# A change to a kernel

A Trainium2 kernel in Tile for eight cores. Each change is traced through the code before it is run; then its result is given, and at the end why.

## The inputs

From the reference program:

~~~python
kernel_name = 'mk_prb_d1_jaxref_r8_3da866'
~~~

The reference program's inputs, by name, type and shape, before any split over the cores:

~~~text
L0_attn_x: bfloat16 [16, 256, 128]
L0_attn_in_proj_w: bfloat16 [4, 384, 128]
L0_attn_in_proj_b: bfloat16 [4, 384]
L0_attn_out_proj_w: bfloat16 [4, 128, 128]
L0_attn_out_proj_b: bfloat16 [4, 128]
L0_attn_ffn1_w: bfloat16 [4, 512, 128]
L0_attn_ffn1_b: bfloat16 [4, 512]
L0_attn_ffn2_w: bfloat16 [4, 128, 512]
L0_attn_ffn2_b: bfloat16 [4, 128]
L0_attn_ln1_w: bfloat16 [4, 128]
L0_attn_ln1_b: bfloat16 [4, 128]
L0_attn_ln2_w: bfloat16 [4, 128]
L0_attn_ln2_b: bfloat16 [4, 128]
L0_attn_final_w: bfloat16 [128]
L0_attn_final_b: bfloat16 [128]
L0_ffn_router_prob: bfloat16 [4, 256, 4]
L0_ffn_norm_w: bfloat16 [128]
L0_ffn_norm_b: bfloat16 [128]
L0_ffn_q_w: bfloat16 [128, 128]
L0_ffn_q_b: bfloat16 [128]
L0_ffn_k_w: bfloat16 [128, 128]
L0_ffn_k_b: bfloat16 [128]
L0_ffn_v_w: bfloat16 [128, 128]
L0_ffn_v_b: bfloat16 [128]
L0_ffn_o_w: bfloat16 [128, 128]
L0_ffn_o_b: bfloat16 [128]
~~~

## The kernel

This version passes the check below. Lines that stand in the diff are not repeated here, as marked.

~~~python
import numpy as np
import ml_dtypes
from concourse import mybir
from concourse.mybir import ActivationFunctionType as AF
from concourse.mybir import AluOpType as ALU
BF = mybir.dt.bfloat16
F32 = mybir.dt.float32
AX = mybir.AxisListType.X
L, D, H, T, NB = 4, 128, 16, 256, 2
EPS = 1e-5
BIG = 1.0e30
def input_shard_spec():
    return {"L0_attn_x": (("core_a", "core_b", "hbm"), None, None)}
def _bf(a):
    return np.asarray(a, np.float32).astype(ml_dtypes.bfloat16)
def _constants():
    c = {}
    p = np.arange(128)
    c["ident"] = np.eye(128)
    km = np.zeros((128, 4, 256))
    for j in range(4):
        km[(p // 8) % 4 == j, j, :] = 1.0
    c["kmask"] = km
    sl = np.zeros((128, 128))
# ... lines 25 to 35 stand in the diff
            hi = _bf(v).astype(np.float64)
            mid = _bf(v - hi).astype(np.float64)
            lo = _bf(v - hi - mid).astype(np.float64)
            for r, part in enumerate((hi, mid, lo)):
                sr[32 * g + r, j] = part
                lc[32 * g + 4 + r, j] = part
            lc[32 * g + j, j] = 1.0
        for j in range(2):
            lcf[32 * g + j, j] = 1.0
    ml = np.zeros((128, 4, 128))
    mlt = np.zeros((128, 4, 128))
    idr = np.zeros((128, 4, 32))
    n = np.arange(128)
    for l in range(32):
        idr[p % 32 == l, :, l] = 1.0
# ... lines 51 to 57 stand in the diff
        a2 = a.reshape(128, -1)
        out[n] = (off, a.shape[1:])
        off += a2.shape[1]
        parts.append(_bf(a2))
    return np.ascontiguousarray(np.concatenate(parts, 1)), out
def kernel(tc, ins, outs):
    nc = tc.nc
    I = {k[3:]: v[tuple(slice(None) for _ in v.shape)] for k, v in ins.items()}
    out = outs[0][:, :, :]
    V, S, G, P, SY = nc.vector, nc.scalar, nc.gpsimd, nc.tensor, nc.sync
    carr, cofs = _constants()
    ctab = nc.inline_tensor(carr, name="ctab")
    c32 = np.zeros((128, 130), np.float32)
    c32[:, :128] = np.eye(128)
    for j in range(2):
# ... lines 73 to 98 stand in the diff
            if len(shp) == 2:
                v = v.rearrange("p (a b) -> p a b", a=shp[0])
            return v
# ... lines 102 to 399 stand in the diff
                    for kb in range(2):
                        P.matmul(pov[:, qb, h, :], pf[kb][:, h, 128 * qb:128 * qb + 128], vaf[2 * b + kb][:, h, :], start=(kb == 0), stop=(kb == 1))
            rc = sm.tile([128, 2, 8, 1], F32, tag="rcf", name="rcf")
# ... lines 403 to 415 stand in the diff
                m = 128 >> e
# ... lines 417 to 444 stand in the diff
~~~

## The check

Each version is built for the chip and then run in the instruction-level simulator with its race detector on. The run must end, and the outputs must be finite and agree with the reference within bounds. A version can fail by a data race, a semaphore race, a deadlock, NaN or inf, wrong values, a read of memory that it has not written, or a refusal by the build. The simulator fills memory that was never written with NaN and refuses most reads of bytes that still belong to an earlier tile. Tile gives a tile its slot at its first write; tiles of one tag take their slots in the order in which the code first writes them, while other ready work may be reordered; a deadlock over slots is found when the kernel is built.

## Change 1, to the kernel above

~~~diff
--- before.py
+++ after.py
@@ -25,11 +25,9 @@
     sr = np.zeros((128, 4, 256))
     lc = np.zeros((128, 4, 256))
     lcf = np.zeros((128, 2, 128))
-    m4 = np.zeros((128, 128))
     k = np.arange(256)
     for g in range(4):
         sl[32 * g:32 * g + 3] = 1.0
-        m4[:, 32 * g + 4:32 * g + 7] = 1.0
         for j in range(4):
             slope = np.float64(2.0 ** (-0.5 * (4 * g + j + 1)))
             v = (np.float32(slope) * k).astype(np.float64)
@@ -51,7 +49,7 @@
         for cc in range(4):
             ml[p % 32 == l, cc, :] = np.where(n < 32 * cc + l, -BIG, 0.0)
             mlt[p % 32 == l, cc, :] = np.where(n > 32 * cc + l, -BIG, 0.0)
-    c.update(sl=sl, sr=sr, lc=lc, lcf=lcf, m4=m4, ml=ml, mlt=mlt, idr=idr)
+    c.update(sl=sl, sr=sr, lc=lc, lcf=lcf, ml=ml, mlt=mlt, idr=idr)
     out, off = {}, 0
     parts = []
     for n, a in c.items():
@@ -67,32 +65,85 @@
     V, S, G, P, SY = nc.vector, nc.scalar, nc.gpsimd, nc.tensor, nc.sync
     carr, cofs = _constants()
     ctab = nc.inline_tensor(carr, name="ctab")
-    c32 = np.zeros((128, 130), np.float32)
-    c32[:, :128] = np.eye(128)
+    csel = np.zeros((128, 2), np.float32)
     for j in range(2):
-        c32[(np.arange(128) // 16) % 2 == j, 128 + j] = 1.0
-    ctab32 = nc.inline_tensor(c32, name="ctab32")
+        csel[(np.arange(128) // 16) % 2 == j, j] = 1.0
+    ctab32 = nc.inline_tensor(csel, name="ctab32")
     from contextlib import ExitStack
+    import heapq
     with ExitStack() as es:
         con = es.enter_context(tc.sbuf_pool(name="con", bufs=1))
         wk = es.enter_context(tc.sbuf_pool(name="wk", bufs=2))
-        sm = es.enter_context(tc.sbuf_pool(name="sm", bufs=4))
-        pb = es.enter_context(tc.sbuf_pool(name="pb", bufs=2))
+        sm = es.enter_context(tc.sbuf_pool(name="sm", bufs=3))
+        pb = es.enter_context(tc.sbuf_pool(name="pb", bufs=1))
         ps = es.enter_context(tc.psum_pool(name="ps", bufs=3))
         pt_ = es.enter_context(tc.psum_pool(name="pt", bufs=3))
-        pm = es.enter_context(tc.psum_pool(name="pm", bufs=2))
+        pm = es.enter_context(tc.psum_pool(name="pm", bufs=1))
         def stile():
             return ps.tile([128, 512], F32, tag="s", name="s")
-        def ttile():
-            return pt_.tile([128, 512], F32, tag="t", name="t")
-        def mis(dt=F32):
-            return pm.tile([128, 512 if dt == F32 else 1024], dt, tag="mis", name="mis")
+        def ttile(dt=F32):
+            return pt_.tile([128, 512 if dt == F32 else 1024], dt, tag="t", name="t")
+        def mis(b, dt=F32):
+            return pm.tile([128, 512 if dt == F32 else 1024], dt, tag=f"mis{b}", name="mis")
         xin = con.tile([128, 4, 128], BF, name="xin")
+        ct = con.tile([128, carr.shape[1]], BF, name="ct")
+        vrow = con.tile([128, 128], BF, name="vrow")
+        wnat = [con.tile([128, 12, 128], BF, name=f"wnat{l}") for l in range(L)]
+        wfn = con.tile([128, 4, 128], BF, name="wfn")
+        ct32 = con.tile([128, 2], F32, name="ct32")
+        bc = con.tile([128, 12, 128], BF, name="bc")
+        nA = cofs["sl"][0]
+        V.memset(vrow[:], 0.0)
+        rows, n = {}, 0
+        vec = []
+        for nm, ap in (
+            ("ln1w", I["attn_ln1_w"]), ("ln1b", I["attn_ln1_b"]),
+            ("bi", I["attn_in_proj_b"].rearrange("l (c d) -> (l c) d", d=128)),
+            ("nw", I["ffn_norm_w"].rearrange("(o d) -> o d", o=1)),
+            ("nb", I["ffn_norm_b"].rearrange("(o d) -> o d", o=1)),
+            ("qb", I["ffn_q_b"].rearrange("(o d) -> o d", o=1)),
+            ("ln2w", I["attn_ln2_w"]), ("ln2b", I["attn_ln2_b"]),
+            ("b1", I["attn_ffn1_b"].rearrange("l (c d) -> (l c) d", d=128)),
+        ):
+            rows[nm] = n
+            vec.append((n, ap))
+            n += ap.shape[0]
+        def vload(eng, i):
+            r, ap = vec[i]
+            eng.dma_start(out=vrow[r:r + ap.shape[0], :], in_=ap)
+        def wload(eng, l, part):
+            w = wnat[l]
+            if part == 0:
+                eng.dma_start(out=w[:, 0:3, :], in_=I["attn_in_proj_w"][l].rearrange("(c o) d -> o c d", o=128))
+            elif part == 1:
+                eng.dma_start(out=w[:, 3, :], in_=I["attn_out_proj_w"][l])
+            elif part == 2:
+                eng.dma_start(out=w[:, 4:8, :], in_=I["attn_ffn1_w"][l].rearrange("(c o) d -> o c d", o=128))
+            else:
+                eng.dma_start(out=w[:, 8:12, :], in_=I["attn_ffn2_w"][l].rearrange("o (c d) -> o c d", d=128))
         SY.dma_start(out=xin[:], in_=I["attn_x"].rearrange("b (q p) d -> p (b q) d", p=128))
-        ct = con.tile([128, carr.shape[1]], BF, name="ct")
-        S.dma_start(out=ct[:], in_=ctab[:])
-        ct32 = con.tile([128, 130], F32, name="ct32")
-        S.dma_start(out=ct32[:], in_=ctab32[:])
+        S.dma_start(out=ct[:, 0:nA], in_=ctab[:, 0:nA])
+        wload(SY, 0, 0)
+        vload(S, 0)
+        vload(S, 1)
+        vload(S, 2)
+        for i in range(3, 9):
+            vload(G, i)
+        SY.dma_start(out=wfn[:, 0, :], in_=I["ffn_q_w"])
+        SY.dma_start(out=wfn[:, 1, :], in_=I["ffn_k_w"])
+        S.dma_start(out=ct[:, nA:], in_=ctab[:, nA:])
+        G.dma_start(out=ct32[:], in_=ctab32[:])
+        SY.dma_start(out=wfn[:, 2, :], in_=I["ffn_v_w"])
+        SY.dma_start(out=wfn[:, 3, :], in_=I["ffn_o_w"])
+        for part in (1, 2, 3):
+            wload(SY, 0, part)
+        for i, nm in ((8, "ffn_v_b"), (9, "ffn_o_b"), (10, "attn_final_w"), (11, "attn_final_b")):
+            G.dma_start(out=bc[:, i, :], in_=I[nm].rearrange("(o d) -> o d", o=1).broadcast_to([128, 128]))
+        G.dma_start(out=bc[:, 0:4, :], in_=I["attn_out_proj_b"].unsqueeze(0).broadcast_to([128, 4, 128]))
+        G.dma_start(out=bc[:, 4:8, :], in_=I["attn_ffn2_b"].unsqueeze(0).broadcast_to([128, 4, 128]))
+        for l in range(1, L):
+            for part in range(4):
+                wload(SY, l, part)
         def C(n):
             o, shp = cofs[n]
             v = ct[:, o:o + int(np.prod(shp))]
@@ -102,298 +153,285 @@
         ident = C("ident")
         nhalf = con.tile([128, 4], F32, name="nhalf")
         V.memset(nhalf[:], -0.5)
-        rows = {}
-        vrow = con.tile([128, 128], BF, name="vrow")
-        V.memset(vrow[:], 0.0)
-        n = 0
-        for nm, ap in (
-            ("bi", I["attn_in_proj_b"].rearrange("l (c d) -> (l c) d", d=128)),
-            ("b1", I["attn_ffn1_b"].rearrange("l (c d) -> (l c) d", d=128)),
-            ("ln1w", I["attn_ln1_w"]), ("ln1b", I["attn_ln1_b"]),
-            ("ln2w", I["attn_ln2_w"]), ("ln2b", I["attn_ln2_b"]),
-            ("nw", I["ffn_norm_w"].rearrange("(o d) -> o d", o=1)),
-            ("nb", I["ffn_norm_b"].rearrange("(o d) -> o d", o=1)),
-            ("qb", I["ffn_q_b"].rearrange("(o d) -> o d", o=1)),
-            ("kb", I["ffn_k_b"].rearrange("(o d) -> o d", o=1)),
-        ):
-            r = ap.shape[0]
-            SY.dma_start(out=vrow[n:n + r, :], in_=ap)
-            rows[nm] = n
-            n += r
-        vps = mis(BF)
-        P.transpose(vps[:, :128], vrow[:], ident)
+        m4 = [con.tile([128, 128], BF, name=f"m4_{i}") for i in range(4)]
+        m4f = [con.tile([128, 128], BF, name=f"m4f_{i}") for i in range(4)]
+        va = [con.tile([128, 16, 9], BF, name=f"va{i}") for i in range(4)]
+        vaf = [con.tile([128, 8, 17], BF, name=f"vaf{i}") for i in range(4)]
+        xfT = con.tile([128, 2, 256], BF, name="xfT")
+        oTf = [con.tile([128, 256], BF, name=f"oTf{b}") for b in range(NB)]
+        for i in range(4):
+            V.memset(m4[i][:], 0.0)
+            V.memset(m4[i][:].rearrange("p (g c) -> p g c", g=4)[:, :, 4:7], 1.0)
+            V.memset(va[i][:], 1.0)
+        for i in range(4):
+            V.memset(m4f[i][:], 0.0)
+            V.memset(vaf[i][:], 1.0)
+        V.memset(xfT[:], 0.0)
+        for b in range(NB):
+            V.memset(oTf[b][:], 0.0)
         vcol = con.tile([128, 128], F32, name="vcol")
-        V.tensor_copy(vcol[:], vps[:, :128])
         def col(nm, i=0):
             return vcol[:, rows[nm] + i:rows[nm] + i + 1]
         qs8 = float(8 ** -0.5)
         bqs = con.tile([128, 4], F32, name="bqs")
-        for l in range(L):
-            V.tensor_scalar(bqs[:, l:l + 1], col("bi", 3 * l), qs8, None, ALU.mult)
-        bc = con.tile([128, 16, 128], BF, name="bc")
-        G.dma_start(out=bc[:, 0:4, :], in_=I["attn_in_proj_b"][:, 256:384].unsqueeze(0).broadcast_to([128, 4, 128]))
-        G.dma_start(out=bc[:, 4:8, :], in_=I["attn_out_proj_b"].unsqueeze(0).broadcast_to([128, 4, 128]))
-        G.dma_start(out=bc[:, 8:12, :], in_=I["attn_ffn2_b"].unsqueeze(0).broadcast_to([128, 4, 128]))
-        for i, nm in enumerate(("ffn_v_b", "ffn_o_b", "attn_final_w", "attn_final_b")):
-            G.dma_start(out=bc[:, 12 + i, :], in_=I[nm].rearrange("(o d) -> o d", o=1).broadcast_to([128, 128]))
-        wnat = []
-        for l in range(L):
-            w = con.tile([128, 12, 128], BF, name=f"wnat{l}")
-            SY.dma_start(out=w[:, 0:3, :], in_=I["attn_in_proj_w"][l].rearrange("(c o) d -> o c d", o=128))
-            SY.dma_start(out=w[:, 3, :], in_=I["attn_out_proj_w"][l])
-            SY.dma_start(out=w[:, 4:8, :], in_=I["attn_ffn1_w"][l].rearrange("(c o) d -> o c d", o=128))
-            SY.dma_start(out=w[:, 8:12, :], in_=I["attn_ffn2_w"][l].rearrange("o (c d) -> o c d", d=128))
-            wnat.append(w)
-        wfn = con.tile([128, 4, 128], BF, name="wfn")
-        for i, nm in enumerate(("q", "k", "v", "o")):
-            SY.dma_start(out=wfn[:, i, :], in_=I[f"ffn_{nm}_w"])
-        wT = []
-        def prep_weights(l):
+        bcx = con.tile([128, 4, 128], F32, name="bcx")
+        wT = {}
+        def vec_setup():
+            vps = ttile(BF)
+            P.transpose(vps[:, :128], vrow[:], ident)
+            V.tensor_copy(vcol[:], vps[:, :128])
+            for l in range(L):
+                V.tensor_scalar(bqs[:, l:l + 1], col("bi", 3 * l), qs8, None, ALU.mult)
+        def prep_qkv(l):
             t = con.tile([128, 12, 128], BF, name=f"wT{l}")
+            wT[l] = t
             tv = t[:].rearrange("p a b -> p (a b)")
-            for c0 in (0, 6):
-                pt = mis(BF)
-                for c in range(6):
-                    P.transpose(pt[:, c * 128:(c + 1) * 128], wnat[l][:, c0 + c, :], ident)
-                S.copy(tv[:, c0 * 128:(c0 + 6) * 128], pt[:, 0:768])
-            wT.append(t)
-        m4 = [con.tile([128, 128], BF, name=f"m4_{i}") for i in range(4)]
-        m4f = [con.tile([128, 128], BF, name=f"m4f_{i}") for i in range(4)]
-        va = [con.tile([128, 16, 9], BF, name=f"va{i}") for i in range(4)]
-        vaf = [con.tile([128, 8, 17], BF, name=f"vaf{i}") for i in range(4)]
-        for i in range(4):
-            G.tensor_copy(m4[i][:], C("m4"))
-            G.memset(m4f[i][:], 0.0)
-            G.memset(va[i][:], 1.0)
-            G.memset(vaf[i][:], 1.0)
-        def stats(src, nb):
-            st = sm.tile([128, nb, 6], F32, tag=f"st{nb}", name="st")
-            mv = sm.tile([128, nb, 2], F32, tag=f"mv{nb}", name="mv")
-            rs = sm.tile([128, nb], F32, tag=f"rs{nb}", name="rs")
-            for i in range(nb):
+            pt = ttile(BF)
+            for c in range(3):
+                P.transpose(pt[:, c * 128:(c + 1) * 128], wnat[l][:, c, :], ident)
+            S.copy(tv[:, 0:384], pt[:, 0:384])
+        def prep_rest(l):
+            t = wT[l]
+            tv = t[:].rearrange("p a b -> p (a b)")
+            pt = ttile(BF)
+            for c in range(3, 8):
+                P.transpose(pt[:, (c - 3) * 128:(c - 2) * 128], wnat[l][:, c, :], ident)
+            V.tensor_copy(tv[:, 384:1024], pt[:, 0:640])
+            pt = ttile(BF)
+            for c in range(8, 12):
+                P.transpose(pt[:, (c - 8) * 128:(c - 7) * 128], wnat[l][:, c, :], ident)
+            S.copy(tv[:, 1024:1536], pt[:, 0:512])
+            bvb = wk.tile([128, 128], BF, tag="bvb", name="bvb")
+            G.tensor_copy(bvb[:], col("bi", 3 * l + 2).broadcast_to([128, 128]))
+            pt = ttile()
+            P.matmul(pt[:, 0:128], bvb[:], t[:, 3, :], start=True, stop=True)
+            V.tensor_tensor(bcx[:, l, :], pt[:, 0:128], bc[:, l, :], ALU.add)
+        def stats(src, b):
+            st = sm.tile([128, 2, 6], F32, tag=f"st{b}", name="st")
+            mv = sm.tile([128, 2, 2], F32, tag=f"mv{b}", name="mv")
+            rs = sm.tile([128, 2], F32, tag=f"rs{b}", name="rs")
+            for i in range(2):
                 V.bn_stats(st[:, i, :], src[:, i, :])
-            for i in range(nb):
+            for i in range(2):
                 V.bn_aggr(mv[:, i, :], st[:, i, :])
-            V.tensor_scalar(rs[:], mv[:, :, 1], EPS, None, ALU.add)
-            G.tensor_tensor(rs[:], rs[:], nhalf[:, 0:nb], ALU.pow)
+            G.tensor_scalar(rs[:], mv[:, :, 1], EPS, None, ALU.add)
+            G.tensor_tensor(rs[:], rs[:], nhalf[:, 0:2], ALU.pow)
             return mv, rs
+        def norm_T(src, b, wcol, bcol, tag):
+            mv, rs = stats(src, b)
+            nmr = sm.tile([128, 2], F32, tag=f"nmr{b}", name="nmr")
+            V.tensor_scalar(nmr[:], mv[:, :, 0], -1.0, None, ALU.mult)
+            G.tensor_tensor(nmr[:], nmr[:], rs[:], ALU.mult)
+            xh = wk.tile([128, 2, 128], BF, tag=f"xh{b}", name="xh")
+            G.tensor_scalar(xh[:, 0, :], src[:, 0, :], rs[:, 0:1], nmr[:, 0:1], ALU.mult, ALU.add)
+            S.activation(xh[:, 1, :], src[:, 1, :], AF.Identity, bias=nmr[:, 1:2], scale=rs[:, 1:2])
+            pt = mis(b, BF)
+            for i in (1, 0):
+                P.transpose(pt[:, i * 128:(i + 1) * 128], xh[:, i, :], ident)
+            xT = wk.tile([128, 256], BF, tag=f"xT{b}", name="xT")
+            V.tensor_scalar(xT[:], pt[:, 0:256], wcol, bcol, ALU.mult, ALU.add)
+            return xT
         x = [con.tile([128, 2, 128], F32, name=f"x{b}") for b in range(NB)]
         base = [con.tile([128, 2, 128], F32, name=f"base{b}") for b in range(NB)]
-        xnf = [con.tile([128, 2, 128], F32, name=f"xnf{b}") for b in range(NB)]
-        for b in range(NB):
+        def input_norm(b):
             xi = xin[:, 2 * b:2 * b + 2, :]
-            mv, rs = stats(xi, 2)
+            mv, rs = stats(xi, b)
             for i in range(2):
                 V.tensor_scalar(x[b][:, i, :], xi[:, i, :], mv[:, i, 0:1], rs[:, i:i + 1], ALU.subtract, ALU.mult)
-        def layer(l):
+        def RG(g):
+            return slice(32 * g, 32 * g + 32)
+        def skew(tiles, dt):
+            n_ = len(tiles)
+            for i in range(n_ + 2):
+                for st in range(3):
+                    if 0 <= i - st < n_:
+                        tiles[i - st][st]()
+                yield dt
+        def layer(b, l):
             W = wT[l]
-            for b in range(NB):
-                mv, rs = stats(x[b], 2)
-                xh = wk.tile([128, 2, 128], BF, tag="xh", name="xh")
-                for i in range(2):
-                    G.tensor_scalar(xh[:, i, :], x[b][:, i, :], mv[:, i, 0:1], rs[:, i:i + 1], ALU.subtract, ALU.mult)
-                xb = wk.tile([128, 2, 128], F32, tag="xb", name="xb")
-                G.tensor_tensor(xb[:], x[b][:], bc[:, 4 + l, :].unsqueeze(1).broadcast_to([128, 2, 128]), ALU.add)
-                pt = mis(BF)
-                for i in range(2):
-                    P.transpose(pt[:, i * 128:(i + 1) * 128], xh[:, i, :], ident)
-                xT = wk.tile([128, 256], BF, tag="xT", name="xT")
-                V.tensor_scalar(xT[:], pt[:, 0:256], col("ln1w", l), col("ln1b", l), ALU.mult, ALU.add)
-                pq = mis()
-                P.matmul(pq[:, 0:256], W[:, 0, :], xT[:], start=True, stop=True)
-                P.matmul(pq[:, 256:512], W[:, 1, :], xT[:], start=True, stop=True)
-                kT = wk.tile([128, 256], BF, tag="kT", name="kT")
-                S.activation(kT[:], pq[:, 256:512], AF.Identity, bias=col("bi", 3 * l + 1))
-                qT = wk.tile([128, 256], BF, tag="qT", name="qT")
-                S.activation(qT[:], pq[:, 0:256], AF.Identity, bias=bqs[:, l:l + 1], scale=qs8)
-                kx = wk.tile([128, 4, 256], BF, tag="kx", name="kx")
-                V.tensor_tensor(kx[:], kT[:].unsqueeze(1).broadcast_to([128, 4, 256]), C("kmask"), ALU.mult)
-                pv = mis()
-                for i in range(2):
-                    P.matmul(pv[:, i * 128:(i + 1) * 128], xT[:, i * 128:(i + 1) * 128], W[:, 2, :], start=True, stop=True)
-                for i in range(2):
-                    V.tensor_tensor(
-                        va[2 * b + i][:, :, 0:8],
-                        pv[:, i * 128:(i + 1) * 128].rearrange("p (h d) -> p h d", h=16),
-                        bc[:, l, :].rearrange("p (h d) -> p h d", h=16), ALU.add)
-                sl, sr, lc, ml, mlt, idr = (C(n_) for n_ in ("sl", "sr", "lc", "ml", "mlt", "idr"))
-                def RG(g):
-                    return slice(32 * g, 32 * g + 32)
-                steps = []
-                def s_tile(qb, g, jj):
-                    r = RG(g)
-                    nj = 4 if qb == 0 else 2
-                    js = slice(nj * jj, nj * jj + nj)
-                    kw = 128 * (qb + 1)
-                    st_ = {}
-                    def main():
-                        st_["t"] = stile()
-                        o = st_["o"] = st_["t"][:].rearrange("p (j k) -> p j k", j=nj)
-                        P.matmul(o, qT[r, 128 * qb:128 * qb + 128], kx[r, js, 0:kw], start=True, stop=False, skip_group_check=True)
-                    def aux():
-                        P.matmul(st_["o"], sl[r, :], sr[r, js, 0:kw], start=False, stop=True, skip_group_check=True)
-                    def mask():
-                        for c in range(4):
-                            P.matmul(st_["o"][:, :, kw - 128 + 32 * c:kw - 96 + 32 * c], ml[r, c, :], idr[r, 0:nj, :], start=False, stop=True, skip_group_check=True)
-                        V.tensor_reduce(m4[2 * b + qb][:, 32 * g + nj * jj:32 * g + nj * jj + nj], st_["o"], AX, ALU.max, negate=True)
-                    return main, aux, mask
-                def t_tile(kb, g, jj):
-                    r = RG(g)
-                    nj = 2 if kb == 0 else 4
-                    q0 = 128 * kb
-                    qw = 256 - q0
-                    st_ = {}
-                    def main():
-                        st_["t"] = ttile()
-                        st_["o"] = st_["t"][:].rearrange("p (j q) -> p j q", j=nj)
-                        for j in range(nj):
-                            P.matmul(st_["o"][:, j, :], kx[r, nj * jj + j, q0:q0 + 128], qT[r, q0:256], start=(j == 0), stop=False, skip_group_check=True)
-                    def aux():
-                        for j in range(nj):
-                            P.matmul(st_["o"][:, j, :], lc[r, nj * jj + j, q0:q0 + 128], R[r, q0:256], start=False, stop=True, skip_group_check=True)
-                    def mask():
-                        for c in range(4):
-                            P.matmul(st_["o"][:, :, 32 * c:32 * c + 32], mlt[r, c, :], idr[r, 0:nj, :], start=False, stop=True, skip_group_check=True)
-                        pk = p0 if kb == 0 else p1
-                        S.activation(pk[:, 4 * g + nj * jj:4 * g + nj * jj + nj, :], st_["o"], AF.Exp)
-                    return main, aux, mask
-                def run(tiles):
-                    n_ = len(tiles)
-                    for i in range(n_ + 2):
-                        for st in range(3):
-                            if 0 <= i - st < n_:
-                                tiles[i - st][st]()
-                run([s_tile(0, g, 0) for g in range(4)] + [s_tile(1, g, jj) for jj in range(2) for g in range(4)])
-                pr = mis(BF)
-                for i in range(2):
-                    P.transpose(pr[:, i * 128:(i + 1) * 128], m4[2 * b + i][:], ident)
-                R = wk.tile([128, 256], BF, tag="R", name="R")
-                V.tensor_copy(R[:], pr[:, 0:256])
-                p0 = pb.tile([128, 16, 256], BF, tag="p0", name="p0")
-                p1 = pb.tile([128, 16, 128], BF, tag="p1", name="p1")
-                run([t_tile(0, g, jj) for jj in range(2) for g in range(4)] + [t_tile(1, g, 0) for g in range(4)])
-                po = mis()
-                pov = po[:, 0:288].rearrange("p (q h d) -> p q h d", q=2, h=16)
-                for h in range(16):
-                    P.matmul(pov[:, 0, h, :], p0[:, h, 0:128], va[2 * b][:, h, :], start=True, stop=True)
-                for h in range(16):
-                    P.matmul(pov[:, 1, h, :], p0[:, h, 128:256], va[2 * b][:, h, :], start=True, stop=False)
-                    P.matmul(pov[:, 1, h, :], p1[:, h, :], va[2 * b + 1][:, h, :], start=False, stop=True)
-                rc = sm.tile([128, 2, 16, 1], F32, tag="rc", name="rc")
-                V.reciprocal(rc[:], pov[:, :, :, 8:9])
-                on = wk.tile([128, 2, 16, 8], BF, tag="on", name="on")
-                V.tensor_tensor(on[:], pov[:, :, :, 0:8], rc[:].broadcast_to([128, 2, 16, 8]), ALU.mult)
-                pt = mis(BF)
-                for i in range(2):
-                    P.transpose(pt[:, i * 128:(i + 1) * 128], on[:, i, :, :].rearrange("p h d -> p (h d)"), ident)
-                oT = wk.tile([128, 256], BF, tag="oT", name="oT")
-                S.copy(oT[:], pt[:, 0:256])
-                pa = mis()
-                for i in range(2):
-                    P.matmul(pa[:, i * 128:(i + 1) * 128], oT[:, i * 128:(i + 1) * 128], W[:, 3, :], start=True, stop=True)
-                V.tensor_tensor(x[b][:], pa[:, 0:256].rearrange("p (a d) -> p a d", a=2), xb[:], ALU.add)
-            for b in range(NB):
-                mv, rs = stats(x[b], 2)
-                xh = wk.tile([128, 2, 128], BF, tag="xh", name="xh2")
-                for i in range(2):
-                    G.tensor_scalar(xh[:, i, :], x[b][:, i, :], mv[:, i, 0:1], rs[:, i:i + 1], ALU.subtract, ALU.mult)
-                xb = wk.tile([128, 2, 128], F32, tag="xb", name="xb2")
-                G.tensor_tensor(xb[:], x[b][:], bc[:, 8 + l, :].unsqueeze(1).broadcast_to([128, 2, 128]), ALU.add)
-                pt = mis(BF)
-                for i in range(2):
-                    P.transpose(pt[:, i * 128:(i + 1) * 128], xh[:, i, :], ident)
-                xT = wk.tile([128, 256], BF, tag="xT", name="xT2")
-                V.tensor_scalar(xT[:], pt[:, 0:256], col("ln2w", l), col("ln2b", l), ALU.mult, ALU.add)
-                hT = wk.tile([128, 4, 256], BF, tag="hT", name="hT")
+            xT = norm_T(x[b], b, col("ln1w", l), col("ln1b", l), "xT")
+            yield 2.2
+            xb = wk.tile([128, 2, 128], F32, tag=f"xb{b}", name="xb")
+            pq = mis(b)
+            P.matmul(pq[:, 256:512], W[:, 1, :], xT[:], start=True, stop=True)
+            P.matmul(pq[:, 0:256], W[:, 0, :], xT[:], start=True, stop=True)
+            kT = wk.tile([128, 256], BF, tag=f"kT{b}", name="kT")
+            S.copy(kT[:], pq[:, 256:512])
+            qT = wk.tile([128, 256], BF, tag=f"qT{b}", name="qT")
+            S.activation(qT[:], pq[:, 0:256], AF.Identity, bias=bqs[:, l:l + 1], scale=qs8)
+            kx = wk.tile([128, 4, 256], BF, tag=f"kx{b}", name="kx")
+            V.tensor_tensor(kx[:], kT[:].unsqueeze(1).broadcast_to([128, 4, 256]), C("kmask"), ALU.mult)
+            yield 1.8
+            sl, sr, lc, ml, mlt, idr = (C(n_) for n_ in ("sl", "sr", "lc", "ml", "mlt", "idr"))
+            def s_tile(qb, g, jj):
+                r = RG(g)
+                nj = 4 if qb == 0 else 2
+                js = slice(nj * jj, nj * jj + nj)
+                kw = 128 * (qb + 1)
+                st_ = {}
+                def main():
+                    st_["t"] = stile()
+                    o = st_["o"] = st_["t"][:].rearrange("p (j k) -> p j k", j=nj)
+                    P.matmul(o, qT[r, 128 * qb:128 * qb + 128], kx[r, js, 0:kw], start=True, stop=False, skip_group_check=True)
+                def aux():
+                    P.matmul(st_["o"], sl[r, :], sr[r, js, 0:kw], start=False, stop=True, skip_group_check=True)
+                def mask():
+                    for c in range(4):
+                        P.matmul(st_["o"][:, :, kw - 128 + 32 * c:kw - 96 + 32 * c], ml[r, c, :], idr[r, 0:nj, :], start=False, stop=True, skip_group_check=True)
+                    V.tensor_reduce(m4[2 * b + qb][:, 32 * g + nj * jj:32 * g + nj * jj + nj], st_["o"], AX, ALU.max, negate=True)
+                return main, aux, mask
+            def t_tile(kb, g, jj):
+                r = RG(g)
+                nj = 2 if kb == 0 else 4
+                q0 = 128 * kb
+                st_ = {}
+                def main():
+                    st_["t"] = ttile()
+                    st_["o"] = st_["t"][:].rearrange("p (j q) -> p j q", j=nj)
+                    for j in range(nj):
+                        P.matmul(st_["o"][:, j, :], kx[r, nj * jj + j, q0:q0 + 128], qT[r, q0:256], start=(j == 0), stop=False, skip_group_check=True)
+                def aux():
+                    for j in range(nj):
+                        P.matmul(st_["o"][:, j, :], lc[r, nj * jj + j, q0:q0 + 128], R[r, q0:256], start=False, stop=True, skip_group_check=True)
+                def mask():
+                    for c in range(4):
+                        P.matmul(st_["o"][:, :, 32 * c:32 * c + 32], mlt[r, c, :], idr[r, 0:nj, :], start=False, stop=True, skip_group_check=True)
+                    pk = p0 if kb == 0 else p1
+                    S.activation(pk[:, 4 * g + nj * jj:4 * g + nj * jj + nj, :], st_["o"], AF.Exp)
+                return main, aux, mask
+            st_ = [s_tile(0, g, 0) for g in range(4)] + [s_tile(1, g, jj) for jj in range(2) for g in range(4)]
+            for k_, dt in enumerate(skew(st_, 0.62)):
+                if k_ == 4:
+                    pv = mis(b)
+                    for i in range(2):
+                        P.matmul(pv[:, i * 128:(i + 1) * 128], xT[:, i * 128:(i + 1) * 128], W[:, 2, :], start=True, stop=True)
+                    for i in range(2):
+                        S.copy(va[2 * b + i][:, :, 0:8], pv[:, i * 128:(i + 1) * 128].rearrange("p (h d) -> p h d", h=16))
+                    G.tensor_tensor(xb[:], x[b][:], bcx[:, l, :].unsqueeze(1).broadcast_to([128, 2, 128]), ALU.add)
+                yield dt
+            pr = mis(b, BF)
+            for i in range(2):
+                P.transpose(pr[:, i * 128:(i + 1) * 128], m4[2 * b + i][:], ident)
+            R = wk.tile([128, 256], BF, tag=f"R{b}", name="R")
+            V.tensor_copy(R[:], pr[:, 0:256])
+            yield 0.8
+            p0 = pb.tile([128, 16, 256], BF, tag=f"p0{b}", name="p0")
+            p1 = pb.tile([128, 16, 128], BF, tag=f"p1{b}", name="p1")
+            yield from skew([t_tile(0, g, jj) for jj in range(2) for g in range(4)] + [t_tile(1, g, 0) for g in range(4)], 0.55)
+            po = mis(b)
+            pov = po[:, 0:288].rearrange("p (q h d) -> p q h d", q=2, h=16)
+            for h in range(16):
+                P.matmul(pov[:, 0, h, :], p0[:, h, 0:128], va[2 * b][:, h, :], start=True, stop=True)
+            for h in range(16):
+                P.matmul(pov[:, 1, h, :], p0[:, h, 128:256], va[2 * b][:, h, :], start=True, stop=False)
+                P.matmul(pov[:, 1, h, :], p1[:, h, :], va[2 * b + 1][:, h, :], start=False, stop=True)
+            rc = sm.tile([128, 2, 16, 1], F32, tag=f"rc{b}", name="rc")
+            V.reciprocal(rc[:], pov[:, :, :, 8:9])
+            on = wk.tile([128, 2, 16, 8], BF, tag=f"on{b}", name="on")
+            V.tensor_tensor(on[:], pov[:, :, :, 0:8], rc[:].broadcast_to([128, 2, 16, 8]), ALU.mult)
+            yield 1.3
+            pt = mis(b, BF)
+            for i in range(2):
+                P.transpose(pt[:, i * 128:(i + 1) * 128], on[:, i, :, :].rearrange("p h d -> p (h d)"), ident)
+            oT = wk.tile([128, 256], BF, tag=f"oT{b}", name="oT")
+            S.copy(oT[:], pt[:, 0:256])
+            pa = mis(b)
+            for i in range(2):
+                P.matmul(pa[:, i * 128:(i + 1) * 128], oT[:, i * 128:(i + 1) * 128], W[:, 3, :], start=True, stop=True)
+            V.tensor_tensor(x[b][:], pa[:, 0:256].rearrange("p (a d) -> p a d", a=2), xb[:], ALU.add)
+            yield 1.5
+            xT2 = norm_T(x[b], b, col("ln2w", l), col("ln2b", l), "xT2")
+            xb2 = wk.tile([128, 2, 128], F32, tag=f"xb{b}", name="xb2")
+            G.tensor_tensor(xb2[:], x[b][:], bc[:, 4 + l, :].unsqueeze(1).broadcast_to([128, 2, 128]), ALU.add)
+            yield 2.2
+            hT = wk.tile([128, 4, 256], BF, tag=f"hT{b}", name="hT")
+            for c in range(4):
+                if c % 2 == 0:
+                    ph = ttile()
+                pc = ph[:, (c % 2) * 256:(c % 2) * 256 + 256]
+                P.matmul(pc, W[:, 4 + c, :], xT2[:], start=True, stop=True)
+                S.activation(hT[:, c, :], pc, AF.Gelu, bias=col("b1", 4 * l + c))
+            yield 1.8
+            py = mis(b)
+            for i in range(2):
                 for c in range(4):
-                    if c % 2 == 0:
-                        ph = ttile()
-                    pc = ph[:, (c % 2) * 256:(c % 2) * 256 + 256]
-                    P.matmul(pc, W[:, 4 + c, :], xT[:], start=True, stop=True)
-                    S.activation(hT[:, c, :], pc, AF.Gelu, bias=col("b1", 4 * l + c))
-                py = mis()
-                for i in range(2):
-                    for c in range(4):
-                        P.matmul(py[:, i * 128:(i + 1) * 128], hT[:, c, i * 128:(i + 1) * 128], W[:, 8 + c, :], start=(c == 0), stop=(c == 3))
-                V.tensor_tensor(x[b][:], py[:, 0:256].rearrange("p (a d) -> p a d", a=2), xb[:], ALU.add)
-        wfT32 = con.tile([128, 2, 128], F32, name="wfT32")
-        wfT = con.tile([128, 2, 128], BF, name="wfT")
-        xfT = con.tile([128, 2, 256], F32, name="xfT")
-        oTf = [con.tile([128, 256], BF, name=f"oTf{b}") for b in range(NB)]
-        qf = con.tile([128, 512], F32, name="qf")
-        kxf = con.tile([128, 2, 512], F32, name="kxf")
-        xfb = con.tile([128, 512], BF, name="xfb")
-        def f_setup():
-            pt = mis(BF)
+                    P.matmul(py[:, i * 128:(i + 1) * 128], hT[:, c, i * 128:(i + 1) * 128], W[:, 8 + c, :], start=(c == 0), stop=(c == 3))
+            V.tensor_tensor(x[b][:], py[:, 0:256].rearrange("p (a d) -> p a d", a=2), xb2[:], ALU.add)
+            yield 1.0
+        wfT = con.tile([128, 4, 128], BF, name="wfT")
+        qf = con.tile([128, 512], BF, name="qf")
+        kxf = con.tile([128, 2, 512], BF, name="kxf")
+        def f_weights():
+            pt = ttile(BF)
             for c in range(4):
                 P.transpose(pt[:, c * 128:(c + 1) * 128], wfn[:, c, :], ident)
-            V.tensor_copy(wfT32[:], pt[:, 0:256].rearrange("p (a b) -> p a b", a=2))
-            V.tensor_copy(wfT[:], pt[:, 256:512].rearrange("p (a b) -> p a b", a=2))
-            G.memset(xfT[:], 0.0)
-            for b in range(NB):
-                G.memset(oTf[b][:], 0.0)
-            px = mis()
-            for b in range(NB):
-                mv, rs = stats(x[b], 2)
-                for i in range(2):
-                    G.tensor_scalar(xnf[b][:, i, :], x[b][:, i, :], mv[:, i, 0:1], rs[:, i:i + 1], ALU.subtract, ALU.mult)
-                G.tensor_tensor(base[b][:], x[b][:], xin[:, 2 * b:2 * b + 2, :], ALU.add)
-                G.tensor_tensor(base[b][:], base[b][:], bc[:, 15, :].unsqueeze(1).broadcast_to([128, 2, 128]), ALU.add)
-                for e in range(4):
-                    m = 128 >> e
-                    pp = slice(64 * (e % 2), 64 * (e % 2) + 64)
-                    V.tensor_tensor(base[b][pp, e // 2, 0:m], base[b][pp, e // 2, 0:m], bc[pp, 13, 0:m], ALU.add)
-                for i in range(2):
-                    P.transpose(px[:, (2 * b + i) * 128:(2 * b + i + 1) * 128], xnf[b][:, i, :], ct32[:, 0:128])
-            pxv = px[:].rearrange("p (b t) -> p b t", b=2)
+            V.tensor_copy(wfT[:].rearrange("p a b -> p (a b)"), pt[:, 0:512])
+        def f_branch(b):
+            t0 = 256 * b
+            lcf = C("lcf")
+            mv, rs = stats(x[b], b)
+            xnf = wk.tile([128, 2, 128], BF, tag="xnf", name="xnf")
+            for i in range(2):
+                V.tensor_scalar(xnf[:, i, :], x[b][:, i, :], mv[:, i, 0:1], rs[:, i:i + 1], ALU.subtract, ALU.mult)
+            G.tensor_tensor(base[b][:], x[b][:], xin[:, 2 * b:2 * b + 2, :], ALU.add)
+            G.tensor_tensor(base[b][:], base[b][:], bc[:, 11, :].unsqueeze(1).broadcast_to([128, 2, 128]), ALU.add)
+            for e in range(4):
+                m = 128 >> e
+                pp = slice(64 * (e % 2), 64 * (e % 2) + 64)
+                G.tensor_tensor(base[b][pp, e // 2, 0:m], base[b][pp, e // 2, 0:m], bc[pp, 9, 0:m], ALU.add)
+            yield 2.0
+            px = ttile(BF)
+            for i in range(2):
+                P.transpose(px[:, i * 128:(i + 1) * 128], xnf[:, i, :], ident)
             for e in range(4):
                 m = 128 >> e
                 ts_ = slice(64 * e, 64 * e + 64)
-                V.tensor_scalar(xfT[0:m, :, ts_], pxv[0:m, :, ts_], col("nw")[0:m, :], col("nb")[0:m, :], ALU.mult, ALU.add)
-            xf2 = xfT[:].rearrange("p b t -> p (b t)")
-            V.tensor_copy(xfb[:], xf2)
-            pq = mis()
-            P.matmul(pq[:], wfT32[:, 0, :], xf2, start=True, stop=True)
-            V.tensor_scalar(qf[:], pq[:], col("qb"), float(128 ** -0.5), ALU.add, ALU.mult)
-            pk = mis()
-            P.matmul(pk[:], wfT32[:, 1, :], xf2, start=True, stop=True)
+                V.tensor_scalar(xfT[0:m, b, ts_], px[0:m, ts_], col("nw")[0:m, :], col("nb")[0:m, :], ALU.mult, ALU.add)
+            yield 1.2
+            pq = ttile()
+            P.matmul(pq[:, 0:256], wfT[:, 0, :], xfT[:, b, :], start=True, stop=True)
+            P.matmul(pq[:, 256:512], wfT[:, 1, :], xfT[:, b, :], start=True, stop=True)
+            V.tensor_scalar(qf[:, t0:t0 + 256], pq[:, 0:256], col("qb"), float(128 ** -0.5), ALU.add, ALU.mult)
             for j in range(2):
-                V.tensor_scalar(kxf[:, j, :], pk[:], col("kb"), ct32[:, 128 + j:129 + j], ALU.add, ALU.mult)
-            pv = mis()
-            for i in range(4):
-                P.matmul(pv[:, i * 128:(i + 1) * 128], xfb[:, i * 128:(i + 1) * 128], wfT[:, 0, :], start=True, stop=True)
-            for i in range(4):
+                S.activation(kxf[:, j, t0:t0 + 256], pq[:, 256:512], AF.Copy, scale=ct32[:, j:j + 1])
+            pv = ttile()
+            for i in range(2):
+                P.matmul(pv[:, i * 128:(i + 1) * 128], xfT[:, b, i * 128:(i + 1) * 128], wfT[:, 2, :], start=True, stop=True)
+            for i in range(2):
                 V.tensor_tensor(
-                    vaf[i][:, :, 0:16], pv[:, i * 128:(i + 1) * 128].rearrange("p (h d) -> p h d", h=8),
-                    bc[:, 12, :].rearrange("p (h d) -> p h d", h=8), ALU.add)
-        def f_attn(b):
-            lcf = C("lcf")
-            t0 = 256 * b
+                    vaf[2 * b + i][:, :, 0:16], pv[:, i * 128:(i + 1) * 128].rearrange("p (h d) -> p h d", h=8),
+                    bc[:, 8, :].rearrange("p (h d) -> p h d", h=8), ALU.add)
+            yield 1.5
             for qb in range(2):
                 for g in range(4):
                     t = stile()
-                    r = slice(32 * g, 32 * g + 32)
+                    r = RG(g)
                     o = t[:].rearrange("p (j k) -> p j k", j=2)
                     P.matmul(o, qf[r, t0 + 128 * qb:t0 + 128 * qb + 128], kxf[r, :, t0:t0 + 256], start=True, stop=True)
                     V.tensor_reduce(m4f[2 * b + qb][:, 32 * g:32 * g + 2], o, AX, ALU.max, negate=True)
-            pr = mis(BF)
+                    yield 0.6
+            pr = ttile(BF)
             for i in range(2):
                 P.transpose(pr[:, i * 128:(i + 1) * 128], m4f[2 * b + i][:], ident)
             R = wk.tile([128, 256], BF, tag="Rf", name="Rf")
             V.tensor_copy(R[:], pr[:, 0:256])
+            yield 0.8
             pf = []
             for kb in range(2):
                 pk = pb.tile([128, 8, 256], BF, tag=f"pf{kb}", name="pf")
                 pf.append(pk)
                 for g in range(4):
                     t = ttile()
-                    r = slice(32 * g, 32 * g + 32)
+                    r = RG(g)
                     for j in range(2):
                         o = t[:, j * 256:j * 256 + 256]
                         P.matmul(o, kxf[r, j, t0 + 128 * kb:t0 + 128 * kb + 128], qf[r, t0:t0 + 256], start=(j == 0), stop=False, skip_group_check=True)
+                    for j in range(2):
+                        o = t[:, j * 256:j * 256 + 256]
                         P.matmul(o, lcf[r, j, :], R[r, :], start=False, stop=True, skip_group_check=True)
                     S.activation(pk[:, 2 * g:2 * g + 2, :], t[:].rearrange("p (j k) -> p j k", j=2), AF.Exp)
-            po = mis()
+                    yield 0.55
+            po = ttile()
             pov = po[:, 0:272].rearrange("p (q h d) -> p q h d", q=2, h=8)
             for qb in range(2):
                 for h in range(8):
@@ -403,42 +441,77 @@
             V.reciprocal(rc[:], pov[:, :, :, 16:17])
             on = wk.tile([128, 2, 8, 16], BF, tag="onf", name="onf")
             V.tensor_tensor(on[:], pov[:, :, :, 0:16], rc[:].broadcast_to([128, 2, 8, 16]), ALU.mult)
-            pt = mis(BF)
+            yield 1.3
+            pt = ttile(BF)
             for i in range(2):
                 P.transpose(pt[:, i * 128:(i + 1) * 128], on[:, i, :, :].rearrange("p h d -> p (h d)"), ident)
             for e in range(4):
                 m = 128 >> e
                 V.tensor_copy(oTf[b][0:m, 64 * e:64 * e + 64], pt[0:m, 64 * e:64 * e + 64])
-            pa = mis()
-            for i in range(2):
-                P.matmul(pa[:, i * 128:(i + 1) * 128], oTf[b][:, i * 128:(i + 1) * 128], wfT[:, 1, :], start=True, stop=True)
+            pa = ttile()
+            for i in range(2):
+                P.matmul(pa[:, i * 128:(i + 1) * 128], oTf[b][:, i * 128:(i + 1) * 128], wfT[:, 3, :], start=True, stop=True)
             for e in range(4):
                 m = 128 >> e
                 pp = slice(64 * (e % 2), 64 * (e % 2) + 64)
                 o = (e // 2) * 128
                 V.tensor_tensor(base[b][pp, e // 2, 0:m], pa[pp, o:o + m], base[b][pp, e // 2, 0:m], ALU.add)
-        prep_weights(0)
-        f_setup()
-        layer(0)
-        for l in range(1, L):
-            prep_weights(l)
-            if l <= 2:
-                f_attn(l - 1)
-            layer(l)
-        mine = con.tile([128, 4, 128], BF, name="mine")
-        for b in range(NB):
-            mv, rs = stats(x[b], 2)
-            xh = wk.tile([128, 2, 128], F32, tag="xfin", name="xfin")
-            for i in range(2):
-                V.tensor_scalar(xh[:, i, :], x[b][:, i, :], mv[:, i, 0:1], rs[:, i:i + 1], ALU.subtract, ALU.mult)
-            V.tensor_tensor(xh[:], xh[:], bc[:, 14, :].unsqueeze(1).broadcast_to([128, 2, 128]), ALU.mult)
-            V.tensor_tensor(mine[:, 2 * b:2 * b + 2, :], xh[:], base[b][:], ALU.add)
-        every = con.tile([128, 8, 512], BF, name="every")
-        with tc.collective(replica_groups=[list(range(8))], shared_outs=[every[:]], sems=1) as cc:
-            (recv,) = cc.sems
-            inc = cc.remote_dma_broadcast_einops(every[:], mine[:].rearrange("p a d -> p (a d)"), remote_sem=recv, repeat="R p f -> S p R f")
-            cc.wait_inc(recv, inc, acquire=[every[:]])
-        ov = out.rearrange("(r b) (q p) d -> p r (b q) d", r=8, p=128)
-        ev = every[:].rearrange("p r (k d) -> p r k d", d=128)
-        SY.dma_start(out=ov[:, 0:4], in_=ev[:, 0:4])
-        S.dma_start(out=ov[:, 4:8], in_=ev[:, 4:8])
+            yield 1.5
+        every = [con.tile([128, 8, 256], BF, name=f"every{b}") for b in range(NB)]
+        ov = out.rearrange("(r b) (q p) d -> b p r q d", r=8, p=128)
+        def finish(b):
+            mv, rs = stats(x[b], b)
+            mine = con.tile([128, 2, 128], BF, name=f"mine{b}")
+            xc = wk.tile([128, 2, 128], F32, tag="xfin", name="xfin")
+            for i in range(2):
+                V.scalar_tensor_tensor(xc[:, i, :], x[b][:, i, :], mv[:, i, 0:1], bc[:, 10, :], ALU.subtract, ALU.mult)
+            for i in range(2):
+                V.scalar_tensor_tensor(mine[:, i, :], xc[:, i, :], rs[:, i:i + 1], base[b][:, i, :], ALU.mult, ALU.add)
+            with tc.collective(replica_groups=[list(range(8))], shared_outs=[every[b][:]], sems=1) as cc:
+                (recv,) = cc.sems
+                inc = cc.remote_dma_broadcast_einops(every[b][:], mine[:].rearrange("p a d -> p (a d)"), remote_sem=recv, repeat="R p f -> S p R f")
+                cc.wait_inc(recv, inc, acquire=[every[b][:]])
+            ev = every[b][:].rearrange("p r (k d) -> p r k d", d=128)
+            SY.dma_start(out=ov[b, :, :, 0], in_=ev[:, :, 0])
+            S.dma_start(out=ov[b, :, :, 1], in_=ev[:, :, 1])
+            yield 8
+        def stream0():
+            input_norm(0)
+            yield 1.5
+            prep_qkv(0)
+            vec_setup()
+            yield 1.0
+            for l in range(L):
+                k_ = 0
+                for dt in layer(0, l):
+                    k_ += 1
+                    if l == 0 and k_ == 8:
+                        prep_rest(0)
+                    if l + 1 < L and k_ == 18:
+                        prep_qkv(l + 1)
+                    if l + 1 < L and k_ == 22:
+                        prep_rest(l + 1)
+                    yield dt
+            yield from finish(0)
+        def stream1():
+            yield 1.0
+            input_norm(1)
+            yield 1.5
+            f_weights()
+            yield 1.0
+            yield from f_branch(1)
+            for l in range(L):
+                yield from layer(1, l)
+            yield from finish(1)
+        def stream2():
+            yield 30.0
+            for dt in f_branch(0):
+                yield dt * 2.5
+        heap = [(0.0, i, s) for i, s in enumerate((stream0(), stream1(), stream2()))]
+        heapq.heapify(heap)
+        while heap:
+            t, i, s = heapq.heappop(heap)
+            try:
+                heapq.heappush(heap, (t + next(s), i, s))
+            except StopIteration:
+                pass
~~~

### Trace

1. The diff, hunk by hunk.
 - Constants: `m4` leaves the table.
 - `ctab32` becomes [128, 2], and ct32 shrinks with it.
 - Pools: sm goes to 3, pb to 1, pm to 1 with tags mis0 and mis1. `ttile` takes a dtype.
 - Loads are reordered. `kb` leaves vrow, and bc has 12 rows in place of 16.
 - Memsets of m4, m4f, va, vaf, xfT and oTf move to V and to the front.
 - New: bcx [128, 4, 128] F32, `vec_setup`, `prep_qkv`, `prep_rest`, `norm_T`.
 - `layer(b, l)` becomes a generator, without k bias and with the v bias folded into bcx.
 - The feed-forward branch becomes `f_branch(b)`, with qf, kxf and xfT in BF.
 - Output: two collectives, every0 and every1. A heap interleaves stream0, stream1 and stream2.

2. PSUM banks. ps has 3 slots under "s", pt has 3 under "t", and pm has mis0 and mis1 at one each. Each tile is 512 F32 or 1024 BF columns, which is 2 KiB. The sum is 3 + 3 + 2 = 8, and the Trainium skill's PSUM page gives 8 banks. It fits exactly.

3. Constant m4. Before, columns 32g+4 to 32g+6 were 1.0 on a zero background. Now `V.memset(m4[i][:], 0.0)` is followed by a memset of `[:, :, 4:7]` over four groups of 32 columns, which are the same columns. Reductions fill 32g+0 to 32g+3. Equal.

4. vrow rows. ln1w 0–3, ln1b 4–7, bi 8–19, nw 20, nb 21, qb 22, ln2w 23–26, ln2b 27–30, b1 31–46. All are below 128. vrow is cleared first, and every nine-entry `vload` index from 0 to 8 is issued. `vec_setup` transposes the whole tile after those writes in code order. Closed.

5. Does dropping the k bias change the attention? q·kb is one constant per query over all keys, and the softmax removes it. R is taken from the same unbiased scores, so the exponent still peaks near zero. This holds for both the layer and the branch.

6. Is the v bias folded correctly? Softmax weights sum to one, so bv passes through as Wo·bv. `bvb` is col("bi", 3l+2) widened to [128, 128], and the matmul with `t[:, 3, :]`, the transposed output projection, gives the same row on every partition. `bc[:, l, :]` is attn_out_proj_b under the new numbering. The algebra is right. The time of the write remains to be checked.

7. Who writes bcx[:, 0, :] before its first read? The only writer is `V.tensor_tensor(bcx[:, l, :], pt[:, 0:128], bc[:, l, :], ALU.add)` in `prep_rest`, called only in stream0. The reader is `G.tensor_tensor(xb[:], x[b][:], bcx[:, l, :]...` in `layer`, under `if k_ == 4`, where that k_ is the enumeration index of the skew.
 Yields of layer(0, 0): number 1 is 2.2 and number 2 is 1.8. Skew index 0 gives number 3, 1 gives 4, 2 gives 5, 3 gives 6. At index 4 the body runs the pv matmuls, the va copies and the xb add, and then gives number 7.
 In stream0, `k_ += 1` counts these yields, and `if l == 0 and k_ == 8: prep_rest(0)` runs after number 8. The read of bcx[:, 0, :] is therefore written one yield before its writer.

8. Can the heap or another stream change that order? Both lines are reached from stream0, so their relative order is fixed whatever stream1 and stream2 do. Neither of those calls `prep_rest`. The tile bcx has no memset either. Tile follows dependencies in traced order, so a read traced first is not made to wait for a later write; the later write is ordered after it. The first access to bcx in the whole kernel is thus a read of a tile with no earlier write. A slot is given at first write, so at that read the tile has not had one.

9. Later layers: prep_rest(l+1) runs after yield 22 of layer l, before the next layer begins. bcx[:, 1..3] are in time. For stream1, layer(1, 0) starts after f_branch(1), which has 2.0 + 1.2 + 1.5 + 8·0.6 + 0.8 + 8·0.55 + 1.3 + 1.5 = 17.5 after 3.5, at about 21. prep_rest(0) falls near 2.5 + 2.2 + 1.8 + 5·0.62, about 10. Only batch 0, layer 0 is early.

10. Which x does f_branch(0) see? The previous code ran `f_setup()` before `layer(0)`, so statistics and base used the freshly normalised x. stream2 first yields 30.0 and then enters f_branch(0). stream0 writes `V.tensor_tensor(x[b][:], pa...` at 2.5 + 2.2 + 1.8 + 14·0.62 + 0.8 + 14·0.55 + 1.3 = 24.98. At 30 the branch takes x[0] after the first attention residual; the next update of x[0] comes at 30.48. `base[0]` and xnf for batch 0 are built from another tensor than before. stream1 runs f_branch(1) before layer(1, 0), so batch 1 is right. This is a second fault, one of values.

11. Do interleaved "t" tiles deadlock? A skew leaves two tiles unmasked between steps, so two skews that overlap would want four of three slots. The blocked first write would then wait on `mask` work of the other stream. That work needs only tiles already holding slots, plus R, p0 or p1, and lc, mlt and idr, and other ready work may be reordered ahead. No cycle shows. mis0 and mis1 are each taken in sequence: pq is read by kT and qT before pv is written, and po by on before the next transpose.

12. Operands. G touches only SBUF in the new lines (rs, nmr, xh, bvb, xb, base), which respects the skill's rule that GPSIMD has no PSUM access. V instructions take at most one PSUM tensor. The V and G memsets start at legal partitions. pb with bufs=1 has separate tags p00, p01, p10, p11, pf0 and pf1, reused only in order.

13. Ranking. The read of bcx[:, 0, :] comes in the seventh segment of the first layer in traced order, before any softmax output of that layer. The stale-x fault of step 10 comes later and would give finite wrong values. If the unwritten read got through, NaN would spread through xb into x[0], but the read itself is met first. The forecast is a read of memory never written.

Verdict before the run: it reads memory that it has not written, or goes out of bounds (chance of passing: 3 in 100).

### Result

The version read memory that it had not written, or went out of bounds.

~~~text
concourse.bass_interp.WorkerFailure: Worker process crashed during simulation: 1 (exit code 1), 2 (exit code 1), 3 (exit code 1), 4 (exit code 1), 5 (exit code 1), 6 (exit code 1), 7 (exit code 1), 8 (exit code 1)
Worker 1 raised RuntimeError: Attempt to read data for sbuf tensor bcx_211 (id: 38) accessed memory that's uninitialized
(The other workers' errors are in this exception's `raised`, and on stderr.)
~~~

## Trying a fix

Step 7 found it: the message's `bcx_211` is `bcx`, whose row 0 is read at skew index 4, before `prep_rest(0)` at `k_ == 8`. It must run by yield 6. Step 10's late read of `x[0]` also needs mending: the first segment of `f_branch(0)` must precede the residual update.

~~~diff
--- before.py
+++ after.py
@@ -486,5 +486,5 @@
                 for dt in layer(0, l):
                     k_ += 1
-                    if l == 0 and k_ == 8:
+                    if l == 0 and k_ == 6:
                         prep_rest(0)
                     if l + 1 < L and k_ == 18:
@@ -505,6 +505,9 @@
             yield from finish(1)
         def stream2():
-            yield 30.0
-            for dt in f_branch(0):
+            yield 2.0
+            br = f_branch(0)
+            next(br)
+            yield 33.0
+            for dt in br:
                 yield dt * 2.5
         heap = [(0.0, i, s) for i, s in enumerate((stream0(), stream1(), stream2()))]
~~~

`prep_rest(0)` is now traced before skew index 4, and `x[0]` is captured at 2.0, after `input_norm(0)` and before 24.98. The rest of the branch stays at 35, clear of the other branch's `pf` tiles. One `xnf` tile lives longer, but two slots serve the only two uses. Remaining risks are the bfloat16 branch missing the bounds, the Pool adds starting at partition 64, and a slot deadlock from the new order. They look moderate. Chance of passing: 77 in 100.

The patched version passed the check.

The run confirms the two hunks together: the unwritten read is gone and the outputs agree, though neither hunk was tested alone and the patched version was not run on a chip. Both put the work at its right place in the trace: `prep_rest(0)` comes two yields earlier, and the first segment of `f_branch(0)` gives up its late start. The write of `x[0]` at 24.98 is now ordered after that segment's reads. "It must run by yield 6" is too strong: moving the `xb` add below the skew loop would also do.

## Why change 1 failed

Tile's dependency tracking decides: a read depends only on writes traced before it. Previously the bias row came from `bc`, loaded before any layer, and `f_setup()` stood before `layer(0)`. For the second fault, a delayed read takes the last value traced before it, so no race shows. A chip would be harmed too, by inference: the add would take whatever bytes lay in SBUF into the residual (not run).

The trace in hindsight. The forecast was right, and by the real cause; step 7 decided it and step 8 closed the heap question. The yield numbers of step 7 and the times in steps 9 and 10 recount correctly.

Step 12 has one false phrase: "The V and G memsets". The changed kernel prints memsets on V only; none is left on G. Step 1 is also wrong to list `m4` among the memsets that move: before the change it was filled by `G.tensor_copy(m4[i][:], C("m4"))`, and its memsets are new.

Step 8's "at that read the tile has not had one" is an inference from the rule that a tile gets its slot at its first write; the message does not show slots, it reports a read of SBUF memory.

Step 11's deadlock doubt is settled for both versions as to the build: the failing one reached simulation, and the patched version passed.

The second fault, in step 10, was not judged by the failing run, which stopped before any outputs were compared. The patched version runs the first segment of `f_branch(0)` at 2.0, before the write that step 10 puts at 24.98, so it is gone by the printed order. No run shows whether the late `x[0]` alone would have exceeded the bounds.

To carry over. When a change interleaves generators by hand-counted yields and moves a setup write into one of them, count the yields to each first read and check that the write is traced earlier; where work is delayed past an in-place update, check which value it then reads.
